# A change to a kernel

A Trainium2 kernel in raw Bass. Each change is traced through the code before it is run; then its result is given, and at the end why.

## The inputs

From the reference program:

~~~python
kernel_name = 'mk_adj_resnorm_d1_adj_r2_a04717'
_drawn_inputs = setup_inputs
def setup_inputs(seed: int=0):
    np.random.seed(seed)
    _w = jnp.asarray
    def _rec_inputs():
        import jax
        import jax.numpy as jnp
        _gk = jax.random.key(seed)
        x = -0.0005207 + 1.001 * jax.random.normal(jax.random.fold_in(_gk, 1), (8192, 128), jnp.float32)
        _w = (1.0 + jnp.arange(8192, dtype=jnp.float32)) ** (-0.5)
        _w = _w / _w.mean()
        _pij = jnp.clip(0.000244141 * _w[:, None] * _w[None, :], 0.0, 1.0)
        _a = jax.random.uniform(jax.random.fold_in(_gk, 2), (8192, 8192)) < _pij
        _a = jnp.logical_or(_a, jnp.eye(8192, dtype=bool))
        _af = _a.astype(jnp.float32)
        _af = _af * jax.random.uniform(jax.random.fold_in(_gk, 3), (8192, 8192), jnp.float32, 0.05, 1)
        adj = _af
        return (x, adj)
    x, adj = _rec_inputs()
    def _L0_gnn_setup():
        import jax, jax.numpy as jnp
        import numpy as np
        N, DIM = (8192, 128)
        def _gru_cell(x, h, W_ih, W_hh, b_ih, b_hh):
            gi = x @ W_ih.T + b_ih
            gh = h @ W_hh.T + b_hh
            i_r, i_z, i_n = jnp.split(gi, 3, axis=-1)
            h_r, h_z, h_n = jnp.split(gh, 3, axis=-1)
            r = jax.nn.sigmoid(i_r + h_r)
            z = jax.nn.sigmoid(i_z + h_z)
            n = jnp.tanh(i_n + r * h_n)
            return (1.0 - z) * n + z * h
        key = jax.random.key(seed)
        ks = jax.random.split(key, 8)
        states = jax.random.normal(ks[0], (N, DIM), dtype=jnp.float32)
        adj = jax.random.uniform(ks[1], (N, N), dtype=jnp.float32)
        s = 1.0 / np.sqrt(DIM)
        W_msg = jax.random.uniform(ks[2], (DIM, DIM), minval=-s, maxval=s, dtype=jnp.float32)
        b_msg = jax.random.uniform(ks[3], (DIM,), minval=-s, maxval=s, dtype=jnp.float32)
        W_ih = jax.random.uniform(ks[4], (3 * DIM, DIM), minval=-s, maxval=s, dtype=jnp.float32)
        W_hh = jax.random.uniform(ks[5], (3 * DIM, DIM), minval=-s, maxval=s, dtype=jnp.float32)
        b_ih = jax.random.uniform(ks[6], (3 * DIM,), minval=-s, maxval=s, dtype=jnp.float32)
        b_hh = jax.random.uniform(ks[7], (3 * DIM,), minval=-s, maxval=s, dtype=jnp.float32)
        return {'states': states, 'adj': adj, 'W_msg': W_msg, 'b_msg': b_msg, 'W_ih': W_ih, 'W_hh': W_hh, 'b_ih': b_ih, 'b_hh': b_hh}
    _L0_gnn_all = _L0_gnn_setup()
    _L0_gnn_in = {k: v for k, v in _L0_gnn_all.items() if k in ('W_msg', 'b_msg', 'W_ih', 'W_hh', 'b_ih', 'b_hh')}
    del _L0_gnn_all
    return {'x': x, 'adj': adj, 'L0_gnn_W_msg': _L0_gnn_in['W_msg'], 'L0_gnn_b_msg': _L0_gnn_in['b_msg'], 'L0_gnn_W_ih': _L0_gnn_in['W_ih'], 'L0_gnn_W_hh': _L0_gnn_in['W_hh'], 'L0_gnn_b_ih': _L0_gnn_in['b_ih'], 'L0_gnn_b_hh': _L0_gnn_in['b_hh']}
def setup_inputs(seed=0):
    import zlib
    import numpy as np
    out = dict(_drawn_inputs(seed))
    spreads = {}
    factors = {'L0_gnn_b_msg': 8.0, 'L0_gnn_b_ih': 3.106, 'L0_gnn_b_hh': 4.993}
    for name, (base, spread) in spreads.items():
        noise = np.random.default_rng([zlib.crc32(name.encode()), seed]).standard_normal(out[name].shape)
        drawn = base * np.exp(spread * noise) if base else spread * noise
        out[name] = jnp.asarray(drawn.astype(out[name].dtype))
    for name, factor in factors.items():
        out[name] = (out[name] * factor).astype(out[name].dtype)
    return out
~~~

## The kernel

This version passes the check below.

~~~python
import concourse.bass as bass
from concourse import mybir
from contextlib import ExitStack
def gated_graph_layer(nc, x, adj, w_msg, b_msg, w_ih, w_hh, b_ih, b_hh, out):
    fp32 = mybir.dt.float32
    f32r = mybir.dt.float32r
    ALU = mybir.AluOpType
    ACT = mybir.ActivationFunctionType
    LANES = 32
    P = 128
    QUADS = P // LANES
    N, D = x.shape
    SPAN = N // QUADS
    BLOCKS = SPAN // LANES
    PER = 4
    SPLIT = PER - 1
    TILES = BLOCKS // PER
    ROWS = PER * P
    GROUPS = ROWS // LANES
    CHUNKS = 4
    QUARTERS = 4
    PIECES = BLOCKS // PER
    PIECES_CHUNK = PIECES // CHUNKS
    COLS = PIECES_CHUNK * PER * LANES
    RAW = 2
    RING = 4
    HALVES = 2
    CHUNK_INC = 16 * QUADS
    EPS = 1e-5
    VE_TILE = PIECES // 2
    LAG = 2
    SP_BANDS = (0, 1)
    ACT_BANDS = (2, 3)
    adj_v = adj.rearrange("(t g c) (h j) -> h t c g j", t=TILES, g=GROUPS, h=QUADS)
    x_v = x.rearrange("(h b c) d -> h c b d", h=QUADS, c=LANES)
    rows_v = x.rearrange("(t h p) d -> t p h d", h=QUADS, t=TILES)
    out_v = out.rearrange("(t h p) d -> t p h d", h=QUADS, t=TILES)
    def by_vector(s):
        return s % 2 == 1
    def ve_lows(s):
        return sum(by_vector(k) for k in range(s)) if s >= 0 else ve_lows(s + PIECES) - VE_TILE
    ctx = ExitStack()
    with ctx:
        def sb(name, shape, dt=fp32):
            return ctx.enter_context(nc.sbuf_tensor(name, shape, dt))
        def bank(name):
            return ctx.enter_context(nc.psum_tensor(name, [P, ROWS], fp32))
        def sem(name):
            return ctx.enter_context(nc.semaphore(name))
        raw = sb("raw", [P, RAW, GROUPS, COLS])
        turned = sb("turned", [P, RING, PER, ROWS])
        high = sb("high", [P, HALVES, SPLIT * ROWS], f32r)
        low = sb("low", [P, HALVES, SPLIT * ROWS], f32r)
        x_high = sb("x_high", [P, TILES, SPLIT * D], f32r)
        x_low = sb("x_low", [P, TILES, SPLIT * D], f32r)
        x_whole = sb("x_whole", [P, TILES, D])
        work = sb("work", [P, 4, ROWS])
        x_stage = raw[:, RAW // 2:, :, :].rearrange("p s g c -> p (s g c)").rearrange("p (b d) -> p b d", d=D)
        x_split = x_stage.rearrange("p (t b) d -> p t (b d)", b=PER)
        agg, mixed, half_hn, y_flat = (work[:, k, :] for k in range(4))
        tanh_z = half_hn
        y = y_flat.rearrange("p (h d) -> p h d", d=D)
        sum_a = sb("sum_a", [P, ROWS])
        msg_high = sb("msg_high", [P, ROWS], f32r)
        msg_low = sb("msg_low", [P, ROWS], f32r)
        state_high = sb("state_high", [P, ROWS], f32r)
        state_low = sb("state_low", [P, ROWS], f32r)
        rows = sb("rows", [P, QUADS, D])
        stats = sb("stats", [P, QUADS, 6])
        moments = sb("moments", [P, QUADS, 2])
        rstd = sb("rstd", [P, QUADS])
        var_eps = sb("var_eps", [P, QUADS])
        eps = sb("eps", [P, QUADS])
        waited = sb("waited", [P, 1])
        zero = sb("zero", [P, QUADS])
        minus_mean = sb("minus_mean", [P, QUADS])
        shift = sb("shift", [P, QUADS])
        minus_half = sb("minus_half", [P, QUADS])
        staged = turned[:, RING - 1, :, :].rearrange("p b (k d) -> p (b k) d", d=D)
        w_rows = staged[:, 0:7, :]
        bias_rows = staged[0:7, 7, :]
        w_msg_t = sb("w_msg_t", [P, D])
        w_high = sb("w_high", [P, 6, D], f32r)
        w_low = sb("w_low", [P, 6, D], f32r)
        ident = sb("ident", [P, P])
        bias = sb("bias", [P, 7])
        half_bias = sb("half_bias", [P, 3])
        ps_a = bank("ps_a")
        ps_b = bank("ps_b")
        ps_m = bank("ps_m")
        ps_h = bank("ps_h")
        ps_r = bank("ps_r")
        ps_z = bank("ps_z")
        ps_n = bank("ps_n")
        ps_high = bank("ps_high")
        W_IR, W_IZ, W_IN, W_HR, W_HZ, W_HN = range(6)
        B_MSG, B_IR, B_IZ, B_IN, B_HR, B_HZ, B_HN = range(7)
        raw_in = [sem(f"raw_in{k}") for k in range(RAW)]
        x_in = [sem(f"x_in{k}") for k in range(QUARTERS)]
        w_in = sem("w_in")
        x_high_done = sem("x_high_done")
        x_low_done = sem("x_low_done")
        piece_turned = sem("piece_turned")
        high_done = sem("high_done")
        low_done = sem("low_done")
        high_copied = sem("high_copied")
        ve_low_done = sem("ve_low_done")
        high_used = sem("high_used")
        piece_used = sem("piece_used")
        ident_done = sem("ident_done")
        consts_done = sem("consts_done")
        w_turned = sem("w_turned")
        w_done = sem("w_done")
        w_high_done = sem("w_high_done")
        w_low_done = sem("w_low_done")
        bias_done = sem("bias_done")
        a_copied = sem("a_copied")
        agg_done = sem("agg_done")
        rows_in = sem("rows_in")
        state_turned = sem("state_turned")
        state_high_done = sem("state_high_done")
        state_done = sem("state_done")
        msg_mm = sem("msg_mm")
        relu_done = sem("relu_done")
        msg_high_done = sem("msg_high_done")
        msg_done = sem("msg_done")
        r_mm = sem("r_mm")
        z_mm = sem("z_mm")
        n_mm = sem("n_mm")
        hn_done = sem("hn_done")
        r_done = sem("r_done")
        z_done = sem("z_done")
        gated = sem("gated")
        cand_in = sem("cand_in")
        cand_done = sem("cand_done")
        state_scaled = sem("state_scaled")
        cand_scaled = sem("cand_scaled")
        hn_mm = sem("hn_mm")
        total_done = sem("total_done")
        sum_turned = sem("sum_turned")
        stats_done = sem("stats_done")
        moments_done = sem("moments_done")
        var_done = sem("var_done")
        rstd_done = sem("rstd_done")
        mean_done = sem("mean_done")
        shift_done = sem("shift_done")
        normed = sem("normed")
        stored = sem("stored")
        block = ctx.enter_context(nc.Block())
        @block.sync
        def _(sp):
            def load_x(q):
                blocks = slice(q * BLOCKS // QUARTERS, (q + 1) * BLOCKS // QUARTERS)
                for h in (0, 2, 1, 3):
                    sp.dma_start(x_stage[LANES * h:LANES * (h + 1), blocks, :],
                                 x_v[h, :, blocks, :]).then_inc(x_in[q], 16)
            def await_split(q):
                sp.wait_ge(x_high_done, 2 * q)
                sp.wait_ge(x_low_done, q)
            def load_chunk(t, q):
                slot = q % RAW
                for h in SP_BANDS:
                    sp.dma_start(raw[LANES * h:LANES * (h + 1), slot, :, :],
                                 adj_v[h, t, :, :, q * COLS:(q + 1) * COLS]).then_inc(raw_in[slot], 16)
            def next_chunk(t, q):
                sp.wait_ge(piece_turned, PIECES * t + PIECES_CHUNK * (q - RAW + 1))
                load_chunk(t, q)
            def load_rows(t):
                if not isinstance(t, int) or t:
                    sp.wait_ge(state_turned, t)
                sp.dma_start(rows[:, :, :], rows_v[t]).then_inc(rows_in, 16)
            def store(u):
                sp.wait_ge(normed, QUADS * (u + 1))
                sp.dma_start(out_v[u], y).then_inc(stored, 16)
            def store_quad(u, h):
                sp.wait_ge(normed, QUADS * u + h + 1)
                sp.dma_start(out_v[u, :, h], y[:, h, :]).then_inc(stored, 16)
            load_x(0)
            load_chunk(0, 0)
            for q in range(1, QUARTERS):
                load_x(q)
            await_split(QUARTERS)
            load_chunk(0, 1)
            load_rows(0)
            for q in range(RAW, CHUNKS):
                next_chunk(0, q)
            for q in range(CHUNKS):
                next_chunk(1, q)
                if q == 0:
                    load_rows(1)
            with sp.Fori(2, TILES) as t:
                for q in range(CHUNKS):
                    if q == 2:
                        store(t - 2)
                    next_chunk(t, q)
                    if q == 0:
                        load_rows(t)
            store(TILES - 2)
            for h in range(QUADS):
                store_quad(TILES - 1, h)
            sp.wait_ge(stored, 16 * (TILES - 1 + QUADS))
        @block.vector
        def _(ve):
            def split_x(q):
                ve.wait_ge(x_high_done, 2 * q + 1)
                ts = slice(q * TILES // QUARTERS, (q + 1) * TILES // QUARTERS)
                nc.vector.tensor_tensor(x_low[:, ts, :], x_split[:, ts, 0:SPLIT * D], x_high[:, ts, :].bitcast(fp32),
                                        ALU.subtract).then_inc(x_low_done, 1)
            def turn(t, s, first):
                q, k = divmod(s, PIECES_CHUNK)
                if k == 0:
                    ve.wait_ge(raw_in[q % RAW], CHUNK_INC * (CHUNKS // RAW * t + q // RAW + 1))
                if first and s == RING - 1:
                    ve.wait_ge(w_turned, 1)
                if not first or s >= RING:
                    ve.wait_ge(high_used, PIECES * t + s - RING + 1)
                    ve.wait_ge(low_done, PIECES * t + s - RING + 1)
                    if by_vector(s - RING):
                        ve.wait_ge(ve_low_done, VE_TILE * t + ve_lows(s - RING + 1))
                src = raw[:, q % RAW, :, k * PER * LANES:(k + 1) * PER * LANES]
                dst = turned[:, s % RING, :, :].rearrange("p b (g c) -> p g b c", c=LANES)
                nc.vector.transpose(dst, src).then_inc(piece_turned, 1)
            def subtract_low(t, s, first):
                ve.wait_ge(high_copied, VE_TILE * t + ve_lows(s) + 1)
                if not first or s >= HALVES:
                    ve.wait_ge(piece_used, PIECES * t + s - HALVES + 1)
                nc.vector.tensor_tensor(low[:, s % HALVES, (SPLIT - 1) * ROWS:], turned[:, s % RING, SPLIT - 1, :],
                                        ps_high[:, :], ALU.subtract).then_inc(ve_low_done, 1)
            def lows(t, s, first):
                if s >= LAG:
                    if by_vector(s - LAG):
                        subtract_low(t, s - LAG, first)
                elif not first and by_vector(PIECES + s - LAG):
                    subtract_low(t - 1, PIECES + s - LAG, False)
            def early(t, s):
                if s == 15:
                    ve.wait_ge(state_high_done, t + 1)
                    nc.vector.tensor_tensor(state_low[:, :], ps_h[:, :], state_high[:, :].bitcast(fp32),
                                            ALU.subtract).then_inc(state_done, 1)
            def gru(u, s):
                if s == 3:
                    ve.wait_ge(piece_used, PIECES * (u + 1))
                    ve.wait_ge(a_copied, u + 1)
                    nc.vector.tensor_tensor(agg, ps_b[:, :], sum_a[:, :], ALU.add).then_inc(agg_done, 1)
                if s == 6:
                    ve.wait_ge(msg_high_done, u + 1)
                    nc.vector.tensor_tensor(msg_low[:, :], ps_m[:, :], msg_high[:, :].bitcast(fp32),
                                            ALU.subtract).then_inc(msg_done, 1)
                if s == 9:
                    ve.wait_ge(r_done, u + 1)
                    nc.vector.scalar_tensor_tensor(mixed, ps_r[:, :], 1.0, half_hn,
                                                   ALU.add, ALU.mult).then_inc(gated, 1)
                if s == 10:
                    ve.wait_ge(gated, u + 1)
                    ve.wait_ge(n_mm, u + 1)
                    nc.vector.tensor_tensor(mixed, ps_n[:, :], mixed, ALU.add).then_inc(cand_in, 1)
                if s == 11:
                    ve.wait_ge(z_done, u + 1)
                    nc.vector.scalar_tensor_tensor(ps_h[:, :], tanh_z, 3.0, ps_h[:, :],
                                                   ALU.add, ALU.mult).then_inc(state_scaled, 1)
                    ve.wait_ge(cand_done, u + 1)
                    nc.vector.scalar_tensor_tensor(mixed, tanh_z, 1.0, ps_n[:, :],
                                                   ALU.subtract, ALU.mult).then_inc(cand_scaled, 1)
                    ve.wait_ge(state_scaled, u + 1)
                    ve.wait_ge(cand_scaled, u + 1)
                    nc.vector.tensor_tensor(mixed, ps_h[:, :], mixed, ALU.subtract).then_inc(total_done, 1)
                if s == 14:
                    ve.wait_ge(sum_turned, u + 1)
                    for h in range(QUADS):
                        nc.vector.bn_stats(stats[:, h, :], ps_m[:, h * D:(h + 1) * D]).then_inc(stats_done, 1)
                    ve.wait_ge(stats_done, QUADS * (u + 1))
                    nc.vector.tensor_copy(waited[:, :], eps[:, 0:1])
                    for h in range(QUADS):
                        nc.vector.bn_aggr(moments[:, h, :], stats[:, h, :]).then_inc(moments_done, 1)
            nc.vector.memset(zero[:, :], 0.0).then_inc(consts_done, 1)
            nc.vector.memset(eps[:, :], 4 * EPS).then_inc(consts_done, 1)
            nc.vector.memset(minus_half[:, :], -0.5).then_inc(consts_done, 1)
            split_x(0)
            ve.wait_ge(w_done, 2)
            nc.vector.tensor_tensor(half_bias[:, 0:2], bias[:, B_IR:B_IR + 2], bias[:, B_HR:B_HR + 2],
                                    ALU.add).then_inc(bias_done, 1)
            nc.vector.tensor_copy(half_bias[:, 2:3], bias[:, B_HN:B_HN + 1]).then_inc(bias_done, 1)
            ve.wait_ge(w_high_done, 2)
            nc.vector.tensor_tensor(w_low[:, 0:3, :], ps_h[:, D:4 * D].rearrange("p (k d) -> p k d", d=D),
                                    w_high[:, 0:3, :].bitcast(fp32), ALU.subtract).then_inc(w_low_done, 1)
            nc.vector.tensor_tensor(w_low[:, 3:6, :], ps_m[:, 0:3 * D].rearrange("p (k d) -> p k d", d=D),
                                    w_high[:, 3:6, :].bitcast(fp32), ALU.subtract).then_inc(w_low_done, 1)
            ve.wait_ge(bias_done, 2)
            nc.vector.tensor_scalar(half_bias[:, :], half_bias[:, :], 0.5, None,
                                    ALU.mult).then_inc(bias_done, 1)
            for s in range(PIECES):
                turn(0, s, True)
                lows(0, s, True)
                if s < QUARTERS - 1:
                    split_x(s + 1)
                early(0, s)
            with ve.Fori(1, TILES) as t:
                for s in range(PIECES):
                    turn(t, s, False)
                    lows(t, s, False)
                    gru(t - 1, s)
                    early(t, s)
            for s in range(PIECES - LAG, PIECES):
                if by_vector(s):
                    subtract_low(TILES - 1, s, False)
            for s in range(PIECES):
                gru(TILES - 1, s)
        @block.scalar
        def _(act):
            act.dma_start(w_rows[:, 0, :], w_msg).then_inc(w_in, 16)
            act.dma_start(w_rows[:, 1:4, :], w_ih.rearrange("(k e) d -> e k d", e=P)).then_inc(w_in, 16)
            act.dma_start(w_rows[:, 4:7, :], w_hh.rearrange("(k e) d -> e k d", e=P)).then_inc(w_in, 16)
            act.dma_start(bias_rows[0:1, :], b_msg.rearrange("(k e) -> k e", k=1)).then_inc(w_in, 16)
            act.dma_start(bias_rows[1:4, :], b_ih.rearrange("(k e) -> k e", e=P)).then_inc(w_in, 16)
            act.dma_start(bias_rows[4:7, :], b_hh.rearrange("(k e) -> k e", e=P)).then_inc(w_in, 16)
            def split_x(q):
                act.wait_ge(x_in[q], 16 * QUADS)
                ts = slice(q * TILES // QUARTERS, (q + 1) * TILES // QUARTERS)
                nc.scalar.activation(x_high[:, ts, :], x_split[:, ts, 0:SPLIT * D], ACT.Copy).then_inc(x_high_done, 1)
                nc.scalar.activation(x_whole[:, ts, :], x_split[:, ts, SPLIT * D:], ACT.Copy).then_inc(x_high_done, 1)
            def load_chunk(t, q):
                slot = q % RAW
                for h in ACT_BANDS:
                    act.dma_start(raw[LANES * h:LANES * (h + 1), slot, :, :],
                                  adj_v[h, t, :, :, q * COLS:(q + 1) * COLS]).then_inc(raw_in[slot], 16)
            def next_chunk(t, s, last):
                q, k = divmod(s, PIECES_CHUNK)
                if k == PIECES_CHUNK - 1:
                    act.wait_ge(piece_turned, PIECES * t + s + 1)
                    if q + RAW < CHUNKS:
                        load_chunk(t, q + RAW)
                    elif not last:
                        load_chunk(t + 1, q + RAW - CHUNKS)
            def round_high(t, s, first):
                act.wait_ge(piece_turned, PIECES * t + s + 1)
                if not first or s >= HALVES:
                    act.wait_ge(high_used, PIECES * t + s - HALVES + 1)
                    act.wait_ge(low_done, PIECES * t + s - HALVES + 1)
                    if by_vector(s - HALVES):
                        act.wait_ge(high_copied, VE_TILE * t + ve_lows(s - HALVES + 1))
                nc.scalar.activation(high[:, s % HALVES, :],
                                     turned[:, s % RING, 0:SPLIT, :].rearrange("p b r -> p (b r)"),
                                     ACT.Copy).then_inc(high_done, 1)
                if by_vector(s):
                    act.wait_ge(high_done, PIECES * t + s + 1)
                    if not first or ve_lows(s):
                        act.wait_ge(ve_low_done, VE_TILE * t + ve_lows(s))
                    nc.scalar.activation(ps_high[:, :], high[:, s % HALVES, (SPLIT - 1) * ROWS:].bitcast(fp32),
                                         ACT.Copy).then_inc(high_copied, 1)
            def early(t, s):
                if s == 13:
                    act.wait_ge(state_turned, t + 1)
                    nc.scalar.activation(state_high[:, :], ps_h[:, :], ACT.Copy).then_inc(state_high_done, 1)
            def gru(u, s):
                if s == 2:
                    act.wait_ge(hn_mm, u + 1)
                    if not isinstance(u, int) or u:
                        act.wait_ge(cand_scaled, u)
                    nc.scalar.activation(half_hn, ps_n[:, :], ACT.Identity, bias=half_bias[:, 2:3],
                                         scale=0.5).then_inc(hn_done, 1)
                if s == 4:
                    act.wait_ge(msg_mm, u + 1)
                    nc.scalar.activation(ps_m[:, :], ps_m[:, :], ACT.Relu,
                                         bias=bias[:, B_MSG:B_MSG + 1]).then_inc(relu_done, 1)
                    act.wait_ge(relu_done, u + 1)
                    nc.scalar.activation(msg_high[:, :], ps_m[:, :], ACT.Copy).then_inc(msg_high_done, 1)
                if s == 7:
                    act.wait_ge(r_mm, u + 1)
                    nc.scalar.activation(ps_r[:, :], ps_r[:, :], ACT.Tanh, bias=half_bias[:, 0:1],
                                         scale=0.5).then_inc(r_done, 1)
                if s == 9:
                    act.wait_ge(z_mm, u + 1)
                    act.wait_ge(gated, u + 1)
                    nc.scalar.activation(tanh_z, ps_z[:, :], ACT.Tanh, bias=half_bias[:, 1:2],
                                         scale=0.5).then_inc(z_done, 1)
                    act.wait_ge(cand_in, u + 1)
                    nc.scalar.activation(ps_n[:, :], mixed, ACT.Tanh,
                                         bias=bias[:, B_IN:B_IN + 1]).then_inc(cand_done, 1)
                if s == 15:
                    act.wait_ge(shift_done, u + 1)
                    if not isinstance(u, int) or u:
                        act.wait_ge(stored, 16 * u)
                    for h in range(QUADS):
                        nc.scalar.activation(y[:, h, :], ps_m[:, h * D:(h + 1) * D], ACT.Identity,
                                             bias=shift[:, h:h + 1], scale=rstd[:, h:h + 1]).then_inc(normed, 1)
            def copy_a(t, s):
                if s == PIECES // 2 + 2:
                    act.wait_ge(piece_used, PIECES * t + PIECES // 2)
                    if not isinstance(t, int) or t:
                        act.wait_ge(agg_done, t)
                    nc.scalar.activation(sum_a[:, :], ps_a[:, :], ACT.Copy).then_inc(a_copied, 1)
            load_chunk(0, 0)
            split_x(0)
            act.wait_ge(w_turned, 1)
            nc.scalar.activation(w_high[:, 0:3, :].rearrange("p k d -> p (k d)"), ps_h[:, D:4 * D],
                                 ACT.Copy).then_inc(w_high_done, 1)
            nc.scalar.activation(w_high[:, 3:6, :].rearrange("p k d -> p (k d)"), ps_m[:, 0:3 * D],
                                 ACT.Copy).then_inc(w_high_done, 1)
            nc.scalar.activation(w_msg_t[:, :], ps_h[:, 0:D], ACT.Copy).then_inc(w_done, 1)
            nc.scalar.activation(bias[:, :], ps_m[:, 3 * D:3 * D + 7], ACT.Copy).then_inc(w_done, 1)
            for s in range(PIECES):
                next_chunk(0, s, False)
                round_high(0, s, True)
                copy_a(0, s)
                early(0, s)
                if s == PIECES - 1:
                    act.wait_ge(bias_done, 3)
                if s < QUARTERS - 1:
                    split_x(s + 1)
                if s == QUARTERS - 2:
                    act.wait_ge(x_high_done, 2 * QUARTERS)
                    act.wait_ge(x_low_done, QUARTERS)
                    load_chunk(0, 1)
            with act.Fori(1, TILES - 1) as t:
                for s in range(PIECES):
                    next_chunk(t, s, False)
                    round_high(t, s, False)
                    copy_a(t, s)
                    gru(t - 1, s)
                    early(t, s)
            for s in range(PIECES):
                next_chunk(TILES - 1, s, True)
                round_high(TILES - 1, s, False)
                copy_a(TILES - 1, s)
                gru(TILES - 2, s)
                early(TILES - 1, s)
            for s in range(PIECES):
                gru(TILES - 1, s)
        @block.gpsimd
        def _(pool):
            nc.gpsimd.memset(ident[:, :], 0.0).then_inc(ident_done, 1)
            pool.wait_ge(ident_done, 1)
            nc.gpsimd.affine_select(out=ident[:, :], in_=ident[:, :], compare_op=ALU.not_equal, fill=1.0, base=0,
                                    pattern=[[-1, P]], channel_multiplier=1).then_inc(ident_done, 1)
            def subtract_low(t, s, first):
                pool.wait_ge(high_done, PIECES * t + s + 1)
                if not first or s >= HALVES:
                    pool.wait_ge(piece_used, PIECES * t + s - HALVES + 1)
                n = (SPLIT - by_vector(s)) * ROWS
                nc.gpsimd.tensor_tensor(low[:, s % HALVES, 0:n],
                                        turned[:, s % RING, :, :].rearrange("p b r -> p (b r)")[:, 0:n],
                                        high[:, s % HALVES, 0:n].bitcast(fp32),
                                        ALU.subtract).then_inc(low_done, 1)
            def gru(u, s):
                if s == 13:
                    pool.wait_ge(moments_done, QUADS * (u + 1))
                    if not isinstance(u, int) or u:
                        pool.wait_ge(normed, QUADS * u)
                    nc.gpsimd.tensor_tensor(var_eps[:, :], moments[:, :, 1], eps[:, :],
                                            ALU.add).then_inc(var_done, 1)
                    pool.wait_ge(var_done, u + 1)
                    nc.gpsimd.tensor_tensor(rstd[:, :], var_eps[:, :], minus_half[:, :],
                                            ALU.pow).then_inc(rstd_done, 1)
                    pool.wait_ge(rstd_done, u + 1)
                    nc.gpsimd.tensor_tensor(minus_mean[:, :], zero[:, :], moments[:, :, 0],
                                            ALU.subtract).then_inc(mean_done, 1)
                    pool.wait_ge(mean_done, u + 1)
                    nc.gpsimd.tensor_tensor(shift[:, :], minus_mean[:, :], rstd[:, :],
                                            ALU.mult).then_inc(shift_done, 1)
            pool.wait_ge(consts_done, 3)
            for s in range(PIECES):
                subtract_low(0, s, True)
            with pool.Fori(1, TILES) as t:
                for s in range(PIECES):
                    subtract_low(t, s, False)
                    gru(t - 1, s)
            for s in range(PIECES):
                gru(TILES - 1, s)
        @block.tensor
        def _(pe):
            def products(t, s, first):
                ps = ps_a if s < PIECES // 2 else ps_b
                if s % (PIECES // 2) == 0 and not first:
                    if s == 0:
                        pe.wait_ge(a_copied, t)
                    else:
                        pe.wait_ge(agg_done, t)
                if first and s % QUARTERS == 0:
                    pe.wait_ge(x_high_done, 2 * (s // QUARTERS + 1))
                    pe.wait_ge(x_low_done, s // QUARTERS + 1)
                pe.wait_ge(piece_turned, PIECES * t + s + 1)
                nc.tensor.matmul(ps[:, :], x_whole[:, s, :], turned[:, s % RING, SPLIT, :],
                                 start=(s % (PIECES // 2) == 0), stop=False)
                pe.wait_ge(high_done, PIECES * t + s + 1)
                for b in range(SPLIT):
                    rhs = high[:, s % HALVES, b * ROWS:(b + 1) * ROWS]
                    nc.tensor.matmul(ps[:, :], x_low[:, s, b * D:(b + 1) * D], rhs, start=False, stop=False)
                    last = nc.tensor.matmul(ps[:, :], x_high[:, s, b * D:(b + 1) * D], rhs, start=False, stop=False)
                last.then_inc(high_used, 1)
            def low_products(t, s):
                ps = ps_a if s < PIECES // 2 else ps_b
                stop = s % (PIECES // 2) == PIECES // 2 - 1
                pe.wait_ge(low_done, PIECES * t + s + 1)
                if by_vector(s):
                    pe.wait_ge(ve_low_done, VE_TILE * t + ve_lows(s) + 1)
                for b in range(SPLIT):
                    last = nc.tensor.matmul(ps[:, :], x_high[:, s, b * D:(b + 1) * D],
                                            low[:, s % HALVES, b * ROWS:(b + 1) * ROWS],
                                            start=False, stop=stop and b == SPLIT - 1)
                last.then_inc(piece_used, 1)
            def in_halves(ps, w, high_half, low_half, start, stop):
                nc.tensor.matmul(ps[:, :], w_low[:, w, :], high_half[:, :], start=start, stop=False)
                nc.tensor.matmul(ps[:, :], w_high[:, w, :], low_half[:, :], start=False, stop=False)
                return nc.tensor.matmul(ps[:, :], w_high[:, w, :], high_half[:, :], start=False, stop=stop)
            def early(t, s):
                if s == 10:
                    pe.wait_ge(rows_in, 16 * (t + 1))
                    if not isinstance(t, int) or t:
                        pe.wait_ge(state_done, t)
                        pe.wait_ge(total_done, t)
                    for h in range(QUADS):
                        last = nc.tensor.transpose(ps_h[:, h * P:(h + 1) * P], rows[:, h, :], ident[:, :])
                    last.then_inc(state_turned, 1)
                if s == 14:
                    pe.wait_ge(state_done, t + 1)
                    if not isinstance(t, int) or t:
                        pe.wait_ge(gated, t)
                    in_halves(ps_r, W_HR, state_high, state_low, True, False)
                if s == 15:
                    if not isinstance(t, int) or t:
                        pe.wait_ge(z_done, t)
                    in_halves(ps_z, W_HZ, state_high, state_low, True, False)
            def gru(u, s):
                if s == 0:
                    if not isinstance(u, int) or u:
                        pe.wait_ge(cand_scaled, u)
                    in_halves(ps_n, W_HN, state_high, state_low, True, True).then_inc(hn_mm, 1)
                if s == 2:
                    pe.wait_ge(agg_done, u + 1)
                    if not isinstance(u, int) or u:
                        pe.wait_ge(normed, QUADS * u)
                    nc.tensor.matmul(ps_m[:, :], w_msg_t[:, :], agg, start=True, stop=True).then_inc(msg_mm, 1)
                if s == 5:
                    pe.wait_ge(msg_done, u + 1)
                    in_halves(ps_r, W_IR, msg_high, msg_low, False, True).then_inc(r_mm, 1)
                if s == 6:
                    in_halves(ps_z, W_IZ, msg_high, msg_low, False, True).then_inc(z_mm, 1)
                    pe.wait_ge(hn_done, u + 1)
                    in_halves(ps_n, W_IN, msg_high, msg_low, True, True).then_inc(n_mm, 1)
                if s == 11:
                    pe.wait_ge(total_done, u + 1)
                    for h in range(QUADS):
                        cols = slice(h * P, (h + 1) * P)
                        last = nc.tensor.transpose(ps_m[:, cols], mixed[:, cols], ident[:, :])
                    last.then_inc(sum_turned, 1)
            pe.wait_ge(ident_done, 2)
            pe.wait_ge(w_in, 16 * 6)
            for k in range(7):
                dst = ps_h[:, k * D:(k + 1) * D] if k < 4 else ps_m[:, (k - 4) * D:(k - 3) * D]
                last = nc.tensor.transpose(dst, w_rows[:, k, :], ident[:, :])
            nc.tensor.transpose(ps_m[:, 3 * D:3 * D + 7], bias_rows, ident[0:7, 0:7]).then_inc(w_turned, 1)
            for s in range(PIECES):
                products(0, s, True)
                if s:
                    low_products(0, s - 1)
                if s == 8:
                    pe.wait_ge(w_done, 2)
                    pe.wait_ge(w_high_done, 2)
                    pe.wait_ge(w_low_done, 2)
                early(0, s)
            with pe.Fori(1, TILES) as t:
                for s in range(PIECES):
                    products(t, s, False)
                    low_products(t - 1, PIECES - 1) if s == 0 else low_products(t, s - 1)
                    gru(t - 1, s)
                    early(t, s)
            low_products(TILES - 1, PIECES - 1)
            for s in range(PIECES):
                gru(TILES - 1, s)
_INS = ["x", "adj", "L0_gnn_W_msg", "L0_gnn_b_msg", "L0_gnn_W_ih", "L0_gnn_W_hh", "L0_gnn_b_ih", "L0_gnn_b_hh"]
def kernel(**inputs):
    import numpy as _np
    import concourse.bacc as _bacc
    from concourse import mybir as _mybir
    from concourse.bass_utils import run_bass_kernel_spmd as _run
    nc = _bacc.Bacc("TRN2", target_bir_lowering=False, num_devices=1)
    arrays, args = {}, []
    for name in _INS:
        a = _np.ascontiguousarray(inputs[name])
        arrays[f"in_{name}"] = a
        args.append(nc.dram_tensor(f"in_{name}", a.shape, _mybir.dt.from_np(a.dtype), kind="ExternalInput").ap())
    out = nc.dram_tensor("out", inputs["x"].shape, _mybir.dt.float32, kind="ExternalOutput").ap()
    gated_graph_layer(nc, *args, out)
    r = _run(nc, [arrays], core_ids=[0])
    return r.results[0]["out"]
~~~

## The check

Each version is built for the chip and then run in the instruction-level simulator with its race detector on. The run must end, and the outputs must be finite and agree with the reference within bounds. A version can fail by a data race, a semaphore race, a deadlock, NaN or inf, wrong values, a read of memory that it has not written, or a refusal by the build. The simulator fills memory that was never written with NaN and refuses most reads of bytes that still belong to an earlier tile.

## Change 1, to the kernel above

~~~diff
--- before.py
+++ after.py
@@ -26,6 +26,7 @@
     RING = 4
     HALVES = 2
     CHUNK_INC = 16 * QUADS
+    HALF = COLS // 2
     EPS = 1e-5
     VE_TILE = PIECES // 2
     LAG = 2
@@ -33,8 +34,10 @@
     ACT_BANDS = (2, 3)
     adj_v = adj.rearrange("(t g c) (h j) -> h t c g j", t=TILES, g=GROUPS, h=QUADS)
     x_v = x.rearrange("(h b c) d -> h c b d", h=QUADS, c=LANES)
-    rows_v = x.rearrange("(t h p) d -> t p h d", h=QUADS, t=TILES)
-    out_v = out.rearrange("(t h p) d -> t p h d", h=QUADS, t=TILES)
+    rows_v = x.rearrange("(t p h) d -> t p h d", h=QUADS, t=TILES)
+    out_v = out.rearrange("(t p h) d -> t p h d", h=QUADS, t=TILES)
+    def x_blocks(q):
+        return slice(q * BLOCKS // QUARTERS, (q + 1) * BLOCKS // QUARTERS)
     def by_vector(s):
         return s % 2 == 1
     def ve_lows(s):
@@ -55,7 +58,7 @@
         x_low = sb("x_low", [P, TILES, SPLIT * D], f32r)
         x_whole = sb("x_whole", [P, TILES, D])
         work = sb("work", [P, 4, ROWS])
-        x_stage = raw[:, RAW // 2:, :, :].rearrange("p s g c -> p (s g c)").rearrange("p (b d) -> p b d", d=D)
+        x_stage = work[:, :, :].rearrange("p k r -> p (k r)").rearrange("p (b d) -> p b d", d=D)
         x_split = x_stage.rearrange("p (t b) d -> p t (b d)", b=PER)
         agg, mixed, half_hn, y_flat = (work[:, k, :] for k in range(4))
         tanh_z = half_hn
@@ -96,6 +99,7 @@
         W_IR, W_IZ, W_IN, W_HR, W_HZ, W_HN = range(6)
         B_MSG, B_IR, B_IZ, B_IN, B_HR, B_HZ, B_HN = range(7)
         raw_in = [sem(f"raw_in{k}") for k in range(RAW)]
+        half_in = [[sem(f"half_in{k}_{j}") for j in range(HALVES)] for k in range(RAW)]
         x_in = [sem(f"x_in{k}") for k in range(QUARTERS)]
         w_in = sem("w_in")
         x_high_done = sem("x_high_done")
@@ -150,13 +154,20 @@
         @block.sync
         def _(sp):
             def load_x(q):
-                blocks = slice(q * BLOCKS // QUARTERS, (q + 1) * BLOCKS // QUARTERS)
-                for h in (0, 2, 1, 3):
-                    sp.dma_start(x_stage[LANES * h:LANES * (h + 1), blocks, :],
-                                 x_v[h, :, blocks, :]).then_inc(x_in[q], 16)
-            def await_split(q):
-                sp.wait_ge(x_high_done, 2 * q)
-                sp.wait_ge(x_low_done, q)
+                if q:
+                    sp.wait_ge(x_high_done, 2 * q)
+                    sp.wait_ge(x_low_done, q)
+                for h in SP_BANDS:
+                    sp.dma_start(x_stage[LANES * h:LANES * (h + 1), :, :],
+                                 x_v[h, :, x_blocks(q), :]).then_inc(x_in[q], 16)
+            def load_half(q, k):
+                slot = q % RAW
+                if q >= RAW:
+                    sp.wait_ge(piece_turned, PIECES_CHUNK * (q - RAW) + (k + 1) * PIECES_CHUNK // 2)
+                for h in SP_BANDS:
+                    sp.dma_start(raw[LANES * h:LANES * (h + 1), slot, :, k * HALF:(k + 1) * HALF],
+                                 adj_v[h, 0, :, :, q * COLS + k * HALF:q * COLS + (k + 1) * HALF]
+                                 ).then_inc(half_in[slot][k], 16)
             def load_chunk(t, q):
                 slot = q % RAW
                 for h in SP_BANDS:
@@ -176,14 +187,20 @@
                 sp.wait_ge(normed, QUADS * u + h + 1)
                 sp.dma_start(out_v[u, :, h], y[:, h, :]).then_inc(stored, 16)
             load_x(0)
-            load_chunk(0, 0)
-            for q in range(1, QUARTERS):
+            load_half(0, 0)
+            sp.dma_start(w_rows[:, 0, :], w_msg).then_inc(w_in, 16)
+            sp.dma_start(w_rows[:, 1:4, :], w_ih.rearrange("(k e) d -> e k d", e=P)).then_inc(w_in, 16)
+            sp.dma_start(w_rows[:, 4:7, :], w_hh.rearrange("(k e) d -> e k d", e=P)).then_inc(w_in, 16)
+            sp.dma_start(bias_rows[0:1, :], b_msg.rearrange("(k e) -> k e", k=1)).then_inc(w_in, 16)
+            sp.dma_start(bias_rows[1:4, :], b_ih.rearrange("(k e) -> k e", e=P)).then_inc(w_in, 16)
+            sp.dma_start(bias_rows[4:7, :], b_hh.rearrange("(k e) -> k e", e=P)).then_inc(w_in, 16)
+            load_half(0, 1)
+            for q in range(1, CHUNKS):
                 load_x(q)
-            await_split(QUARTERS)
-            load_chunk(0, 1)
-            load_rows(0)
-            for q in range(RAW, CHUNKS):
-                next_chunk(0, q)
+                load_half(q, 0)
+                load_half(q, 1)
+                if q == 1:
+                    load_rows(0)
             for q in range(CHUNKS):
                 next_chunk(1, q)
                 if q == 0:
@@ -204,12 +221,14 @@
             def split_x(q):
                 ve.wait_ge(x_high_done, 2 * q + 1)
                 ts = slice(q * TILES // QUARTERS, (q + 1) * TILES // QUARTERS)
-                nc.vector.tensor_tensor(x_low[:, ts, :], x_split[:, ts, 0:SPLIT * D], x_high[:, ts, :].bitcast(fp32),
+                nc.vector.tensor_tensor(x_low[:, ts, :], x_split[:, :, 0:SPLIT * D], x_high[:, ts, :].bitcast(fp32),
                                         ALU.subtract).then_inc(x_low_done, 1)
             def turn(t, s, first):
                 q, k = divmod(s, PIECES_CHUNK)
-                if k == 0:
-                    ve.wait_ge(raw_in[q % RAW], CHUNK_INC * (CHUNKS // RAW * t + q // RAW + 1))
+                if first and k % (PIECES_CHUNK // 2) == 0:
+                    ve.wait_ge(half_in[q % RAW][k // (PIECES_CHUNK // 2)], CHUNK_INC * (q // RAW + 1))
+                elif not first and k == 0:
+                    ve.wait_ge(raw_in[q % RAW], CHUNK_INC * (CHUNKS // RAW * (t - 1) + q // RAW + 1))
                 if first and s == RING - 1:
                     ve.wait_ge(w_turned, 1)
                 if not first or s >= RING:
@@ -275,24 +294,26 @@
             nc.vector.memset(zero[:, :], 0.0).then_inc(consts_done, 1)
             nc.vector.memset(eps[:, :], 4 * EPS).then_inc(consts_done, 1)
             nc.vector.memset(minus_half[:, :], -0.5).then_inc(consts_done, 1)
-            split_x(0)
-            ve.wait_ge(w_done, 2)
-            nc.vector.tensor_tensor(half_bias[:, 0:2], bias[:, B_IR:B_IR + 2], bias[:, B_HR:B_HR + 2],
-                                    ALU.add).then_inc(bias_done, 1)
-            nc.vector.tensor_copy(half_bias[:, 2:3], bias[:, B_HN:B_HN + 1]).then_inc(bias_done, 1)
-            ve.wait_ge(w_high_done, 2)
-            nc.vector.tensor_tensor(w_low[:, 0:3, :], ps_h[:, D:4 * D].rearrange("p (k d) -> p k d", d=D),
-                                    w_high[:, 0:3, :].bitcast(fp32), ALU.subtract).then_inc(w_low_done, 1)
-            nc.vector.tensor_tensor(w_low[:, 3:6, :], ps_m[:, 0:3 * D].rearrange("p (k d) -> p k d", d=D),
-                                    w_high[:, 3:6, :].bitcast(fp32), ALU.subtract).then_inc(w_low_done, 1)
-            ve.wait_ge(bias_done, 2)
-            nc.vector.tensor_scalar(half_bias[:, :], half_bias[:, :], 0.5, None,
-                                    ALU.mult).then_inc(bias_done, 1)
-            for s in range(PIECES):
+            def prepare_weights():
+                ve.wait_ge(w_done, 2)
+                nc.vector.tensor_tensor(half_bias[:, 0:2], bias[:, B_IR:B_IR + 2], bias[:, B_HR:B_HR + 2],
+                                        ALU.add).then_inc(bias_done, 1)
+                nc.vector.tensor_copy(half_bias[:, 2:3], bias[:, B_HN:B_HN + 1]).then_inc(bias_done, 1)
+                ve.wait_ge(w_high_done, 2)
+                nc.vector.tensor_tensor(w_low[:, 0:3, :], ps_h[:, D:4 * D].rearrange("p (k d) -> p k d", d=D),
+                                        w_high[:, 0:3, :].bitcast(fp32), ALU.subtract).then_inc(w_low_done, 1)
+                nc.vector.tensor_tensor(w_low[:, 3:6, :], ps_m[:, 0:3 * D].rearrange("p (k d) -> p k d", d=D),
+                                        w_high[:, 3:6, :].bitcast(fp32), ALU.subtract).then_inc(w_low_done, 1)
+                ve.wait_ge(bias_done, 2)
+                nc.vector.tensor_scalar(half_bias[:, :], half_bias[:, :], 0.5, None,
+                                        ALU.mult).then_inc(bias_done, 1)
+            for s in range(PIECES):
+                if s % PIECES_CHUNK == 0:
+                    split_x(s // PIECES_CHUNK)
                 turn(0, s, True)
                 lows(0, s, True)
-                if s < QUARTERS - 1:
-                    split_x(s + 1)
+                if s == 2:
+                    prepare_weights()
                 early(0, s)
             with ve.Fori(1, TILES) as t:
                 for s in range(PIECES):
@@ -307,17 +328,34 @@
                 gru(TILES - 1, s)
         @block.scalar
         def _(act):
-            act.dma_start(w_rows[:, 0, :], w_msg).then_inc(w_in, 16)
-            act.dma_start(w_rows[:, 1:4, :], w_ih.rearrange("(k e) d -> e k d", e=P)).then_inc(w_in, 16)
-            act.dma_start(w_rows[:, 4:7, :], w_hh.rearrange("(k e) d -> e k d", e=P)).then_inc(w_in, 16)
-            act.dma_start(bias_rows[0:1, :], b_msg.rearrange("(k e) -> k e", k=1)).then_inc(w_in, 16)
-            act.dma_start(bias_rows[1:4, :], b_ih.rearrange("(k e) -> k e", e=P)).then_inc(w_in, 16)
-            act.dma_start(bias_rows[4:7, :], b_hh.rearrange("(k e) -> k e", e=P)).then_inc(w_in, 16)
+            def load_x(q):
+                if q:
+                    act.wait_ge(x_high_done, 2 * q)
+                    act.wait_ge(x_low_done, q)
+                for h in ACT_BANDS:
+                    act.dma_start(x_stage[LANES * h:LANES * (h + 1), :, :],
+                                  x_v[h, :, x_blocks(q), :]).then_inc(x_in[q], 16)
+            def load_half(q, k):
+                slot = q % RAW
+                if q >= RAW:
+                    act.wait_ge(piece_turned, PIECES_CHUNK * (q - RAW) + (k + 1) * PIECES_CHUNK // 2)
+                for h in ACT_BANDS:
+                    act.dma_start(raw[LANES * h:LANES * (h + 1), slot, :, k * HALF:(k + 1) * HALF],
+                                  adj_v[h, 0, :, :, q * COLS + k * HALF:q * COLS + (k + 1) * HALF]
+                                  ).then_inc(half_in[slot][k], 16)
             def split_x(q):
                 act.wait_ge(x_in[q], 16 * QUADS)
                 ts = slice(q * TILES // QUARTERS, (q + 1) * TILES // QUARTERS)
-                nc.scalar.activation(x_high[:, ts, :], x_split[:, ts, 0:SPLIT * D], ACT.Copy).then_inc(x_high_done, 1)
-                nc.scalar.activation(x_whole[:, ts, :], x_split[:, ts, SPLIT * D:], ACT.Copy).then_inc(x_high_done, 1)
+                nc.scalar.activation(x_high[:, ts, :], x_split[:, :, 0:SPLIT * D], ACT.Copy).then_inc(x_high_done, 1)
+                nc.scalar.activation(x_whole[:, ts, :], x_split[:, :, SPLIT * D:], ACT.Copy).then_inc(x_high_done, 1)
+            def prepare_weights():
+                act.wait_ge(w_turned, 1)
+                nc.scalar.activation(w_high[:, 0:3, :].rearrange("p k d -> p (k d)"), ps_h[:, D:4 * D],
+                                     ACT.Copy).then_inc(w_high_done, 1)
+                nc.scalar.activation(w_high[:, 3:6, :].rearrange("p k d -> p (k d)"), ps_m[:, 0:3 * D],
+                                     ACT.Copy).then_inc(w_high_done, 1)
+                nc.scalar.activation(w_msg_t[:, :], ps_h[:, 0:D], ACT.Copy).then_inc(w_done, 1)
+                nc.scalar.activation(bias[:, :], ps_m[:, 3 * D:3 * D + 7], ACT.Copy).then_inc(w_done, 1)
             def load_chunk(t, q):
                 slot = q % RAW
                 for h in ACT_BANDS:
@@ -389,28 +427,41 @@
                     if not isinstance(t, int) or t:
                         act.wait_ge(agg_done, t)
                     nc.scalar.activation(sum_a[:, :], ps_a[:, :], ACT.Copy).then_inc(a_copied, 1)
-            load_chunk(0, 0)
+            load_x(0)
+            load_half(0, 0)
             split_x(0)
-            act.wait_ge(w_turned, 1)
-            nc.scalar.activation(w_high[:, 0:3, :].rearrange("p k d -> p (k d)"), ps_h[:, D:4 * D],
-                                 ACT.Copy).then_inc(w_high_done, 1)
-            nc.scalar.activation(w_high[:, 3:6, :].rearrange("p k d -> p (k d)"), ps_m[:, 0:3 * D],
-                                 ACT.Copy).then_inc(w_high_done, 1)
-            nc.scalar.activation(w_msg_t[:, :], ps_h[:, 0:D], ACT.Copy).then_inc(w_done, 1)
-            nc.scalar.activation(bias[:, :], ps_m[:, 3 * D:3 * D + 7], ACT.Copy).then_inc(w_done, 1)
-            for s in range(PIECES):
-                next_chunk(0, s, False)
+            load_half(0, 1)
+            load_x(1)
+            for s in range(PIECES):
                 round_high(0, s, True)
                 copy_a(0, s)
                 early(0, s)
+                if s == 1:
+                    prepare_weights()
+                    load_half(1, 0)
+                if s == 3:
+                    split_x(1)
+                    load_half(1, 1)
+                if s == 4:
+                    load_x(2)
+                if s == 5:
+                    load_half(2, 0)
+                if s == 6:
+                    split_x(2)
+                if s == 7:
+                    load_half(2, 1)
+                    load_x(3)
+                if s == 8:
+                    load_half(3, 0)
+                if s == 10:
+                    load_half(3, 1)
+                if s == 11:
+                    split_x(3)
+                if s == 13:
+                    load_chunk(1, 0)
                 if s == PIECES - 1:
                     act.wait_ge(bias_done, 3)
-                if s < QUARTERS - 1:
-                    split_x(s + 1)
-                if s == QUARTERS - 2:
-                    act.wait_ge(x_high_done, 2 * QUARTERS)
-                    act.wait_ge(x_low_done, QUARTERS)
-                    load_chunk(0, 1)
+                    load_chunk(1, 1)
             with act.Fori(1, TILES - 1) as t:
                 for s in range(PIECES):
                     next_chunk(t, s, False)
@@ -509,7 +560,8 @@
                         pe.wait_ge(state_done, t)
                         pe.wait_ge(total_done, t)
                     for h in range(QUADS):
-                        last = nc.tensor.transpose(ps_h[:, h * P:(h + 1) * P], rows[:, h, :], ident[:, :])
+                        cols = ps_h[:, :].rearrange("d (p h) -> d h p", h=QUADS)[:, h, :]
+                        last = nc.tensor.transpose(cols, rows[:, h, :], ident[:, :])
                     last.then_inc(state_turned, 1)
                 if s == 14:
                     pe.wait_ge(state_done, t + 1)
@@ -540,8 +592,8 @@
                 if s == 11:
                     pe.wait_ge(total_done, u + 1)
                     for h in range(QUADS):
-                        cols = slice(h * P, (h + 1) * P)
-                        last = nc.tensor.transpose(ps_m[:, cols], mixed[:, cols], ident[:, :])
+                        cols = mixed.rearrange("d (p h) -> d h p", h=QUADS)[:, h, :]
+                        last = nc.tensor.transpose(ps_m[:, h * P:(h + 1) * P], cols, ident[:, :])
                     last.then_inc(sum_turned, 1)
             pe.wait_ge(ident_done, 2)
             pe.wait_ge(w_in, 16 * 6)
~~~

### Trace

**Step 1. Hunks in order.**
- `HALF = COLS // 2` is new.
- `rows_v` and `out_v` become `(t p h)`. `x_blocks(q)` is new.
- `x_stage` moves from `raw` slot 1 to `work`, which also holds agg, mixed, half_hn and y.
- Four semaphores `half_in[slot][half]` are new.
- SP: `load_x` is split by bands and gated. `load_half` is new. Weight loads move to SP. `await_split` and `next_chunk(0, q)` go.
- Vector: `split_x` reads all four tiles of `x_split`. `turn` waits on `half_in` in tile 0 and on rebased `raw_in` afterwards. `prepare_weights` moves to s = 2, and `split_x` to s = 0, 4, 8, 12.
- ACT: half of the x and adj loads, `prepare_weights` at s = 1, and a hand-placed schedule in tile 0.
- PE: the state transpose writes strided columns of `ps_h`, and the final transpose reads strided columns of `mixed`.

**Step 2. Shapes.** N = 8192, D = 128, BLOCKS = 64, TILES = 16, PIECES = 16, PIECES_CHUNK = 4, COLS = 512, HALF = 256. `work` is [128, 4, 512], or 2048 elements per partition, which is 16 blocks of 128. `x_blocks(q)` is 16q to 16q+16, so the DMA shapes [32, 16, 128] agree. `x_split` is [128, 4, 512]. The slice `ts` has four tiles, so x_high [128, 4, 384] and x_whole [128, 4, 128] match their sources. `load_half` has shape [32, 16, 256] on both sides. A half covers two pieces of 128 columns. No SBUF tensor is added.

**Step 3. Does the row permutation stay consistent?** With `(t p h)`, `rows[p, h, :]` holds row 512t + 4p + h. The transpose writes `"d (p h) -> d h p"` at h, which is column 4p + h. So column j of `ps_h` is row 512t + j, the order that `turned` gives the messages. At the end, `ps_m[p, h*128 + d]` takes `mixed` column 4p + h, and `out_v[u]` puts it at row 512u + 4p + h. `store_quad` uses the same view. The permutation cancels.

Is the strided PSUM output legal? The data is fp32, so the Trainium skill's PSUM warning about transposes of 1- or 2-byte elements, whose stepped outputs land elsewhere, does not apply. Its four writes name disjoint columns within one 2 KiB bank. A clear of the written-bits leaves data in place, and nothing accumulates onto `ps_h` afterwards. The steps lie along the free dimension. This costs speed only.

**Step 4. x staging, reuse of one buffer.** Each `x_in[q]` receives four DMAs, two from SP and two from ACT, so 64, and ACT waits for `16 * QUADS` = 64. Can load q+1 overwrite data still being read? Both queues wait for `x_high_done` ≥ 2(q+1) and `x_low_done` ≥ q+1. That covers both ACT copies and the Vector subtract of quarter q. For q = 3 the values are 6 and 3. No partial count is accepted.

**Step 5. Do gate writes meet the staged x?** The last readers are ACT `split_x(3)` after s = 11 and Vector `split_x(3)` at s = 12. PE `products(0, 12)` waits for `x_high_done` 8 and `x_low_done` 4. First writes into `work` follow. ACT writes half_hn after `hn_mm` 1, which PE posts later than piece 12. Vector writes agg after `piece_used` 16, also from PE. mixed follows agg through the chain, and y comes last. Every path goes through PE, which has seen all reads.

**Step 6. adj halves in tile 0.** `half_in[slot][k]` gets 64 per chunk. Chunks 0 and 1 need no gate, since slot 1 no longer carries x. For chunk 2, half 0, the gate is `piece_turned` ≥ 2, and for half 1 it is 4. For chunk 3 they are 6 and 8. Those are exactly the pieces that read the half being overwritten. Vector waits 64 at s = 0, 2, 4, 6 and 128 at s = 8, 10, 12, 14. Could increments of chunk 2 fill a wait of chunk 0? Chunk 2's load needs piece 1 turned, which comes after Vector saw 64. So counts never mix.

**Step 7. Handover to `raw_in`.** At t = 1, q = 0, the wait is 64·(0+0+1) = 64. At q = 2 it is 128, and at t = 2, q = 0 it is 192. SP's first `raw_in` load is `next_chunk(1, 0)`, gated at 16 − 4 = 12, and `(1, 1)` at 16. ACT issues `load_chunk(1, 0)` after `round_high(0, 13)`, which waited for 14, and `load_chunk(1, 1)` after s = 15, which waited for 16. Inside the Fori at t = 1, s = 3, ACT loads (1, 2), so no chunk is missed or doubled. The last-tile code is untouched.

**Step 8. Weights.** SP issues six loads, so `w_in` reaches 96. They land in `turned` slot 3, and `turn(0, 3)` waits for `w_turned`. PE transposes into `ps_h` and `ps_m`. ACT copies both at s = 1. Vector waits for `w_done` 2 and `w_high_done` 2 before reading the banks, so two engines never share a bank there. PE rewrites `ps_h` at s = 10, after its s = 8 waits, which include `w_low_done` 2. ACT waits for `bias_done` 3 before any gate work.

**Step 9. Deadlock, early trips.** ACT: `split_x(0)` needs SP's first instructions only. `load_x(1)` needs Vector `split_x(0)`, first in the s = 0 trip. By s = 1 ACT has rounded pieces 0 and 1 and posted `high_copied` 1, then waits for `w_turned`. PE needs only ident and `w_in`. Vector turns 0, 1, 2 and then waits in `prepare_weights` at s = 2; ACT needs only piece 1 to get there. At s = 3 ACT needs `piece_turned` 4 and `ve_low_done` 1, and Vector supplies both in its s = 3 trip. Then `split_x(1)` needs x_in[1], whose SP half waits for 2 and 1, already reached.

**Step 10. Deadlock, middle.** Vector s = 4 needs `x_high_done` 3, posted by ACT at s = 3; `half_in[1][0]` was issued by ACT at s = 1. At s = 4 ACT `load_x(2)` needs `x_low_done` 2, from Vector s = 4 before its turn. At s = 7 ACT issues `load_half(2, 1)` and then waits in `load_x(3)` for `x_low_done` 3, posted in Vector s = 8 before turn 8. Vector reaches it after `subtract_low(0, 5)`, which needs `high_copied` 3, posted by ACT at s = 5, and `piece_used` 4. PE posts that after `products(0, 4)`, needing only x quarter 1. No cycle.

**Step 11. Deadlock, late.** Turn 12 needs `half_in[1][0]` at 128: ACT issues its part at s = 8, SP after `load_x(3)`. ACT `split_x(3)` at s = 11 needs `piece_turned` 12 and `ve_low_done` 5, both from Vector s = 11. Vector s = 12 then sees `x_high_done` 7. `copy_a` at s = 10 needs `piece_used` 8, which follows `products(0, 8)` on x quarter 2, split at ACT s = 6 and Vector s = 8. `state_turned` 1 comes from PE s = 10, with `load_rows(0)` issued by SP at q = 1. The schedule ends.

**Step 12. Forecast.** No fault was found. The riskiest new access is x staged in `work`, overwritten three times and then by the gates. `act.wait_ge(x_low_done, q)` with its `x_high_done` partner, the SP twins and PE's wait at s = 12 close it. The version is expected to pass.

Verdict before the run: it passes the check (chance of passing: 90 in 100).

### Result

The version passed the check. It also gave the right result on a Trainium2 chip.

## Why change 1 passed

A near version failed with a semaphore race:

~~~text
SemaphoreRace: DVE (I-203) waits for semaphore $100 raw_in0 >= 64, which can be met by SP (I-54) (incremented it to 16), Activation (I-527) (incremented it to 32), SP (I-55) (incremented it to 48), Activation (I-528) (incremented it to 64) and also by Activation (I-532) (incremented it to 80), SP (I-62) (incremented it to 96), Activation (I-533) (incremented it to 112), SP (I-63) (incremented it to 128): on hardware the wait may pass after either.
~~~

From that version to this one:

~~~diff
--- before.py
+++ after.py
@@ -28,5 +28,4 @@
     CHUNK_INC = 16 * QUADS
     HALF = COLS // 2
-    FIRST_EXTRA = CHUNK_INC * CHUNKS // RAW
     EPS = 1e-5
     VE_TILE = PIECES // 2
@@ -101,4 +100,5 @@
         B_MSG, B_IR, B_IZ, B_IN, B_HR, B_HZ, B_HN = range(7)
         raw_in = [sem(f"raw_in{k}") for k in range(RAW)]
+        half_in = [[sem(f"half_in{k}_{j}") for j in range(HALVES)] for k in range(RAW)]
         x_in = [sem(f"x_in{k}") for k in range(QUARTERS)]
         w_in = sem("w_in")
@@ -168,5 +168,5 @@
                     sp.dma_start(raw[LANES * h:LANES * (h + 1), slot, :, k * HALF:(k + 1) * HALF],
                                  adj_v[h, 0, :, :, q * COLS + k * HALF:q * COLS + (k + 1) * HALF]
-                                 ).then_inc(raw_in[slot], 16)
+                                 ).then_inc(half_in[slot][k], 16)
             def load_chunk(t, q):
                 slot = q % RAW
@@ -227,7 +227,7 @@
                 q, k = divmod(s, PIECES_CHUNK)
                 if first and k % (PIECES_CHUNK // 2) == 0:
-                    ve.wait_ge(raw_in[q % RAW], CHUNK_INC * (2 * (q // RAW) + k // (PIECES_CHUNK // 2) + 1))
-                elif k == 0:
-                    ve.wait_ge(raw_in[q % RAW], CHUNK_INC * (CHUNKS // RAW * t + q // RAW + 1) + FIRST_EXTRA)
+                    ve.wait_ge(half_in[q % RAW][k // (PIECES_CHUNK // 2)], CHUNK_INC * (q // RAW + 1))
+                elif not first and k == 0:
+                    ve.wait_ge(raw_in[q % RAW], CHUNK_INC * (CHUNKS // RAW * (t - 1) + q // RAW + 1))
                 if first and s == RING - 1:
                     ve.wait_ge(w_turned, 1)
@@ -343,5 +343,5 @@
                     act.dma_start(raw[LANES * h:LANES * (h + 1), slot, :, k * HALF:(k + 1) * HALF],
                                   adj_v[h, 0, :, :, q * COLS + k * HALF:q * COLS + (k + 1) * HALF]
-                                  ).then_inc(raw_in[slot], 16)
+                                  ).then_inc(half_in[slot][k], 16)
             def split_x(q):
                 act.wait_ge(x_in[q], 16 * QUADS)
~~~

The easiest place to break was the counting of adjacency halves. `load_half(0, 0)` and `load_half(0, 1)` write one slot, and nothing between them waits for the first half to land (ACT waits only on `x_in[0]`, in `split_x(0)`), so all eight DMAs can be in flight.

In the near version both halves ended in `.then_inc(raw_in[slot], 16)`. The first `turn` waited for 64 of a possible 128, the increments of four DMAs out of eight. The message lists SP I-54, I-55 and Activation I-527, I-528 reaching 64, then Activation I-532, I-533 and SP I-62, I-63 reaching 128; these are likely half 0 and half 1. Increments from half 1 could stand in for missing ones from half 0, and the transpose would read columns not yet landed.

The rule is the Trainium skill's DMA page: two DMAs in flight on one semaphore can satisfy a wait early, so each in-flight slot needs its own. The message reports the same hazard.

`.then_inc(half_in[slot][k], 16)` gives each half its own count. A semaphore is reused only by the chunk two later, whose load (with q now that later chunk) is gated by `PIECES_CHUNK * (q - RAW) + (k + 1) * PIECES_CHUNK // 2`, reached only after `turn` passed the earlier wait. `raw_in` therefore starts at zero for tile 1, which `(t - 1)` matches.

The trace in hindsight. Step 6 decided it: separate `half_in` counts, waits of 64 then 128, and the second use of each gated by pieces already turned. Step 7 completes it: `raw_in` waits of 64, 128 and 192 recount correctly, with SP gates 12 and 16. The staging gates 6 and 3, `ve_low_done` 5 and `high_copied` 3 also recount. The pass, with the right result on the chip, settles the strided `ps_h` transpose of step 3 and the hand-placed ACT order of steps 9 to 11. Step 6 asked about chunk 2 against chunk 0; it did not ask about half 1 against half 0, which the separate semaphores close.

To carry over. When a load is cut into parts that are in flight together and waited for separately, check that each part has its own semaphore and that the increments of its next use are ordered after the earlier wait or after the increments which that wait counted.
